# A change to a kernel

A Trainium2 kernel in raw Bass. Each change is traced through the code before it is run; then its result is given, and at the end why.

## The inputs

From the reference program:

~~~python
kernel_name = 'mk_conv_seq_d2_conv_nchw128_4f1c5e'
~~~

The reference program's inputs, by name, type and shape:

~~~text
x: float32 [4, 128, 64, 64]
L0_conv_norm_w: float32 [128]
L0_conv_norm_b: float32 [128]
L0_conv_qkv_w: float32 [384, 128]
L0_conv_qkv_b: float32 [384]
L0_conv_proj_w: float32 [128, 128]
L0_conv_proj_b: float32 [128]
L1_conv_w1: float32 [128, 128, 3, 3]
L1_conv_g1: float32 [128]
L1_conv_b1: float32 [128]
L1_conv_w_off: float32 [18, 128, 3, 3]
L1_conv_b_off: float32 [18]
L1_conv_w2: float32 [128, 128, 3, 3]
L1_conv_g2: float32 [128]
L1_conv_b2: float32 [128]
~~~

## The kernel

This version passes the check below. Parts that the changes do not touch are left out, as marked.

~~~python
import concourse.bass as bass
from concourse import mybir
from contextlib import ExitStack
F32 = mybir.dt.float32
F16 = mybir.dt.float16
I32 = mybir.dt.int32
ALU = mybir.AluOpType
ACT = mybir.ActivationFunctionType
AX = mybir.AxisListType
B, C, HH, WW = 4, 128, 64, 64
N = HH * WW
NG_SIZE = C // 32
EPS = 1e-5
NCH = N // 512
SBQ = 256
NSB = N // SBQ
UPS = 8
GPS = N // 256
LAG = 3
PSCALE = 2.0 ** 14
TAPS = 9
NOFF = 2 * TAPS
WIN = 6
BLOCKS = WIN // 2
UNITS = 3 * BLOCKS
REACH = float(WIN // 2 - 1)
SHIFTS = (HH + WIN - 1) // WIN
GAP = WIN * (SHIFTS + 1)
HALF_TILES = 16
XT_WINDOWS = 2 * HALF_TILES + WIN - 1
ROWS = 2 * WIN * SHIFTS + (B - 1) * (HH + GAP) + GAP + 32 + XT_WINDOWS
TOP = WIN // 2
OPEN = 32
W_QKV, W_PROJ = 0, 3 * C
W_1 = W_PROJ + C
W_2 = W_1 + TAPS * C
W_OFF = W_2 + TAPS * C
W_MM = W_OFF + TAPS * NOFF
V_NW, V_NB, V_BQ, V_BK, V_BV, V_BP, V_G1, V_B1, V_G2, V_B2 = range(W_MM, W_MM + 10)
W_BOFF = W_MM + 10
W_ALL = W_BOFF + NOFF
K_ID, K_GRP, K_ONE, K_YC = 0, 128, 256, 384
K_JH = K_YC + TAPS
K_YI = K_JH + WIN
K_ALL = K_YI + WW
GN_STEPS = 9
L1_VAR1, L1_AB1, L1_MAX, L1_GT, L1_FLAG, L1_VAR2, L1_AB2 = 2, 5, 9, 11, 14, 16, 19
def build(nc, x, weights, consts, out):
    x1_dram = nc.dram_tensor("x1_scratch", [B, C, N], F32, kind="Internal").ap()
    xt_dram = nc.dram_tensor("xt_scratch", [ROWS * WW, 2 * C], F16, kind="Internal").ap()
# ... lines 51 to 53 left out
    with ctx:
        def sem(name):
            return ctx.enter_context(nc.semaphore(name))
        def sb_in(scope, name, shape, dt):
            return scope.enter_context(nc.sbuf_tensor(name, shape, dt))
        WF = sb_in(ctx, "weights_f32", [128, W_ALL], F32)
        WH = sb_in(ctx, "weights_hi", [128, W_MM], F16)
        WL = sb_in(ctx, "weights_lo", [128, W_MM], F16)
        CN = sb_in(ctx, "constants", [128, K_ALL], F32)
        OW1 = sb_in(ctx, "offset_w_hi_lo", [128, TAPS, 2 * NOFF], F16)
        OW2 = sb_in(ctx, "offset_w_hi_zero", [128, TAPS, 2 * NOFF], F16)
        SM = sb_in(ctx, "small", [128, 64], F32)
        ZT = sb_in(ctx, "zeros_f16", [128, 768], F16)
        CNT = sb_in(ctx, "pass_counts", [1, 2], I32)
        ident = CN[:, K_ID:K_ID + 128]
        l0 = ExitStack()
        XIN = sb_in(l0, "x_image", [128, N], F32)
# ... lines 71 to 78 left out
        P = sb_in(l0, "probs", [128, 2, 2, N], F32)
# ... lines 80 to 83 left out
        XR = sb_in(l0, "x_residual", [128, 2, SBQ], F32)
        XO = sb_in(l0, "x1_out", [128, 2, SBQ], F32)
        NM = sb_in(l0, "neg_max", [128, 2, 2, 4], F32)
        NMF = sb_in(l0, "neg_max_row", [128, 2, 2, 1], F32)
        LS = sb_in(l0, "chunk_sums", [128, 2, 2, 4], F32)
        AL = sb_in(l0, "chunk_rescale", [128, 2, 2, 4], F32)
        BE = sb_in(l0, "chunk_factor", [128, 2, 2, 4], F32)
        TS = sb_in(l0, "sum_scratch", [128, 2, 2, 6], F32)
        GATE = sb_in(l0, "pool_gate", [128, 4], F32)
        ST6 = sb_in(l0, "gn_stats", [128, NCH, 6], F32)
        l0.close()
        l1 = ExitStack()
        Y = sb_in(l1, "y1_then_z", [128, B, N], F32)
        OFF = sb_in(l1, "offsets", [128, B * 32, NOFF], F32)
        PY = sb_in(l1, "sample_cols", [128, B * 32, TAPS], F32)
        BS = sb_in(l1, "bn_stats", [128, B * NCH, 6], F32)
        XS = sb_in(l1, "xt_stage", [128, 2, 4, 2 * C], F16)
        l1a = ExitStack()
        XC = sb_in(l1a, "x1_rows", [128, 4, 512], F32)
        PDh = sb_in(l1a, "padded_hi", [128, HH + 2, WW + 2], F16)
        PDl = sb_in(l1a, "padded_lo", [128, HH + 2, WW + 2], F16)
        HT = sb_in(l1a, "h1_rows", [128, 4, 512], F32)
        OE = sb_in(l1a, "offset_rows", [128, 2, 512], F32)
        OR = sb_in(l1a, "offset_parts", [128, B * 32, 2 * NOFF], F32)
        l1a.close()
        l1b = ExitStack()
        XT = sb_in(l1b, "xt_windows", [128, 2, 2, (XT_WINDOWS + 1) // 2, 2 * C], F16)
        HX = sb_in(l1b, "row_hats", [128, 2, HALF_TILES * TAPS, WIN], F32)
        DD = sb_in(l1b, "col_distance", [128, 2, TAPS, WW], F32)
        HY = sb_in(l1b, "col_hats", [128, 2, TAPS, WW], F32)
        SS = sb_in(l1b, "interp", [128, 2, TAPS, WIN, WW], F32)
        STh = sb_in(l1b, "interpT_hi", [128, 3, 384], F16)
        STl = sb_in(l1b, "interpT_lo", [128, 3, 384], F16)
        SOh = sb_in(l1b, "sampled_hi", [128, 3, 384], F16)
        SOl = sb_in(l1b, "sampled_lo", [128, 3, 384], F16)
        l1b.close()
        l1c = ExitStack()
        FX = sb_in(l1c, "final", [128, 4 * B, N // 4], F32)
        l1c.close()
        l1.close()
        PS = ctx.enter_context(nc.psum_tensor("psum", [128, 8, 512], F32))
        s_w = sem("weights_loaded")
        s_k = sem("constants_loaded")
        s_zf = sem("zero_rows_stored")
        s_open = sem("opened")
        s_set = sem("setup_steps")
        s_wh = sem("weights_hi_ready")
        s_ws = sem("weights_ready")
        s_bp = sem("bias_product")
        s_pz = sem("pool_cleared")
        s_x = sem("image_loaded")
        s_xr = [sem(f"residual_loaded{i}") for i in range(2)]
        s_xo = [sem(f"x1_stored{i}") for i in range(2)]
        s_xc = [sem(f"rows_loaded{i}") for i in range(4)]
        s_xs = [sem(f"xt_stored{i}") for i in range(2)]
        s_ld = [sem(f"windows_loaded{i}") for i in range(2)]
        s_fx = [sem(f"final_loaded{i}") for i in range(B)]
        s_fo = sem("final_stored")
        names = dict(
            gn="gn_steps", gp="gn_product", rs="gn_rstd", h32="h_affine", hh="h_hi_ready", hl="h_lo_ready",
            qkv="qkv_product", evh="qkv_hi_ready", evl="qkv_lo_ready",
            S="scores", mx="chunk_max", exp="chunk_exp", nm="row_max", al="rescale", bc="sum_steps",
            be="factor", pp="probs_scaled", T="probs_transposed", hi="probsT_hi_ready", lo="probsT_lo_ready",
            av="values", oh="attn_hi_ready", ol="attn_lo_ready", pj="projected", x1="x1_ready",
            chi="rows_hi_ready", clo="rows_lo_ready", cv="conv1", ye="y1_ready", bs="y1_stats",
            hA="h1_ready", hp="h1_split", of="offset_conv", oe="offset_rows_ready", ot="offset_transposed",
            oc="offset_copied", xt="h1_transposed", xth="h1T_hi_ready", xe="h1T_ready",
            hd="row_distance", hb="row_abs", hx="row_hats_ready", pq="interp_part_ready", dd="distance_ready", ab="distance_abs", hy="col_hat_ready", pr="interp_ready",
            tt="interp_transposed", th="interpT_hi_ready", tl="interpT_lo_ready", mm="sampled",
            xh="sampled_hi_ready", xl="sampled_lo_ready", c2="conv2", z="z_added", dsh="shift_steps",
            l1="bn_steps", l1p="bn_rstd", fl="flag_product", fz="z_cleared", fr="final_sum", fa="final_relu")
        s = {k: sem(v) for k, v in names.items()}
        def after(eng, key, count):
            eng.wait_ge(s[key], count + OPEN)
        def stored(eng, slot_sem, n):
            eng.wait_ge(slot_sem, n * 16 + OPEN)
        def vec(i):
            return WF[:, i:i + 1]
        block = ctx.enter_context(nc.Block())
        def product(eng, key, hid, q, tl, half, par, dx):
            after(eng, "hx", hid + 1)
            after(eng, "hy", q + 1)
            after(eng, "tt", (q - 1) * UNITS)
            hy = HY[:, par, 3 * dx:3 * dx + 3, None, :].to_broadcast([128, 3, WIN, WW])
            hx = HX[:, half, bass.ds(tl * TAPS + 3 * dx, 3), :].rearrange("p k j -> p (k j)")
            eng.tensor_tensor(SS[:, par, 3 * dx:3 * dx + 3, :, :], hy, hx[:, :, None].to_broadcast([128, 3 * WIN, WW]),
                              ALU.mult).then_inc(s[key], 1)
        @block.sync
        def _(sp):
# ... lines 173 to 177 left out
            for i in range(B + 1):
                r0 = i * (HH + GAP)
                dst = xt_dram[r0 * WW:(r0 + GAP) * WW, :].rearrange("(p a b) c -> p a (b c)", p=128, b=3)
                sp.dma_start(dst, ZT[:, None, :].to_broadcast([128, GAP * WW // 384, 768])).then_inc(s_zf, 16)
            def superblocks(b):
                with sp.Fori(0, NSB // 2) as t:
                    for par in range(2):
                        after(sp, "x1", b * NSB + t * 2 + (par - 1))
                        sp.dma_start(XR[:, par, :], x[b, :, bass.ds(t * (2 * SBQ) + par * SBQ, SBQ)]).then_inc(s_xr[par], 16)
                    for par in range(2):
                        after(sp, "x1", b * NSB + t * 2 + (par + 1))
                        sp.dma_start(x1_dram[b, :, bass.ds(t * (2 * SBQ) + par * SBQ, SBQ)], XO[:, par, :]).then_inc(s_xo[par], 16)
            with sp.Fori(0, B - 1) as b:
                after(sp, "hl", (b + 1) * NCH)
                sp.dma_start(XIN[:, :], x[b + 1]).then_inc(s_x, 16)
                superblocks(b)
            superblocks(B - 1)
            for par in range(2):
                stored(sp, s_xo[par], B * NSB // 2)
            with sp.Fori(0, B) as b:
                for rb in range(NCH):
                    after(sp, "clo", b * NCH + (rb - 3))
                    sp.dma_start(XC[:, rb % 4, :], x1_dram[b, :, 512 * rb:512 * rb + 512]).then_inc(s_xc[rb % 4], 16)
            with sp.Fori(0, B) as b:
                for rb in range(NCH):
                    after(sp, "xe", b * NCH + (rb + 1))
                    row = b * (HH + GAP) + (GAP + 8 * rb)
                    sp.dma_start(xt_dram[bass.ds(row * WW, 8 * WW), :].rearrange("(t p) c -> p t c", p=128),
                                 XS[:, rb % 2, :, :]).then_inc(s_xs[rb % 2], 16)
            for i in range(2):
                stored(sp, s_xs[i], B * NCH // 2)
            sp.wait_ge(s_zf, 16 * (B + 1))
            after(sp, "l1", L1_FLAG)
            npass = sp.value_load(CNT[0:1, 0:1], min_val=1, max_val=2 * SHIFTS + 1)
            first = sp.value_load(CNT[0:1, 1:2], min_val=0, max_val=SHIFTS)
            with sp.Fori(0, npass) as n:
                with sp.Fori(0, B) as b:
                    for half in range(2):
                        row = (n + first) * WIN + b * (HH + GAP) + (GAP - TOP + 32 * half - WIN * SHIFTS)
                        after(sp, "z", n * 128 + b * 32 + (half - 1) * HALF_TILES)
                        for odd in range(2):
                            for w0, w1 in ((0, 10), (10, XT_WINDOWS // 2 + 1 - odd)):
                                src = xt_dram[bass.ds((row + (odd + 2 * w0)) * WW, (w1 - w0) * 128), :]
                                sp.dma_start(XT[:, half, odd, w0:w1, :],
                                             src.rearrange("(w p) c -> p w c", p=128)).then_inc(s_ld[half], 16)
            for i in range(4 * B):
                if i == 0:
                    after(sp, "z", npass * 128 - HALF_TILES)
                if i == 4:
                    after(sp, "z", npass * 128)
                sp.dma_start(FX[:, i, :], x1_dram[i // 4, :, 1024 * (i % 4):1024 * (i % 4) + 1024]).then_inc(s_fx[i // 4], 16)
            for i in range(4 * B):
                after(sp, "fa", i + 1)
                sp.dma_start(out[i // 4, :, 1024 * (i % 4):1024 * (i % 4) + 1024], FX[:, i, :]).then_inc(s_fo, 16)
            sp.wait_ge(s_fo, 4 * B * 16)
        @block.gpsimd
        def _(po):
            for k in s:
                po.sem_inc(s[k], OPEN)
            for k in s_xo + s_xs:
                po.sem_inc(k, OPEN)
            po.sem_inc(s_open, 1)
            po.memset(ZT[:, :], 0.0).then_inc(s_pz, 1)
            po.memset(OW2[:, :, :], 0.0).then_inc(s_pz, 1)
            po.memset(SM[:, 0:1], -0.5).then_inc(s_pz, 1)
            po.memset(SM[:, 1:2], 1.0).then_inc(s_pz, 1)
            po.wait_ge(s_pz, 4)
            with po.Fori(0, B) as b:
                after(po, "gn", b * GN_STEPS + 6)
                po.tensor_tensor(SM[:, 8:9], SM[:, 7:8], SM[:, 0:1], ALU.pow).then_inc(s["rs"], 1)
                with po.Fori(0, NSB // 2) as t:
                    for par in range(2):
                        for i in range(2):
# ... lines 251 to 255 left out
                                pj = P[:, par, i, 1024 * j:1024 * j + 1024]
                                po.tensor_scalar(pj, pj, BE[:, par, i, j:j + 1], PSCALE, ALU.mult, ALU.mult).then_inc(s["pp"], 1)
            after(po, "x1", B * NSB)
            after(po, "pj", B * NSB)
            po.memset(OE[:, :, :], 0.0)
            for t in (PDh, PDl):
                po.memset(t[:, 0, :], 0.0)
                po.memset(t[:, HH + 1, :], 0.0)
                po.memset(t[:, 1:HH + 1, 0:1], 0.0)
                po.memset(t[:, 1:HH + 1, WW + 1:WW + 2], 0.0).then_inc(s_pz, 1)
            after(po, "l1", L1_VAR1)
            po.tensor_tensor(SM[:, 12:13], SM[:, 11:12], SM[:, 0:1], ALU.pow).then_inc(s["l1p"], 1)
            after(po, "hA", B * NCH)
            for b in range(B):
                po.memset(Y[:, b, :], 0.0).then_inc(s["fz"], 1)
            after(po, "l1", L1_FLAG)
            npass = po.value_load(CNT[0:1, 0:1], min_val=1, max_val=2 * SHIFTS + 1)
            def distance(q, tile, par):
                after(po, "hy", q - 1)
                py = PY[:, bass.ds(tile, 1), :].rearrange("p a k -> p (a k)")
                po.tensor_tensor(DD[:, par, :, :], CN[:, K_YI:K_YI + WW][:, None, :].to_broadcast([128, TAPS, WW]),
                                 py[:, :, None].to_broadcast([128, TAPS, WW]), ALU.subtract).then_inc(s["dd"], 1)
            def products(hid, q, tl, half, par):
                for dx in (1, 2):
                    product(po, "pq", hid, q, tl, half, par, dx)
            def row_distance(half, t0):
                po.tensor_tensor(HX[:, half, :, :].rearrange("p (t k) j -> p t k j", k=TAPS),
                                 CN[:, K_JH:K_JH + WIN][:, None, None, :].to_broadcast([128, HALF_TILES, TAPS, WIN]),
                                 OFF[:, bass.ds(t0, HALF_TILES), 0:TAPS][:, :, :, None].to_broadcast([128, HALF_TILES, TAPS, WIN]),
                                 ALU.subtract).then_inc(s["hd"], 1)
            with po.Fori(0, npass) as n:
                after(po, "pr", n * 128)
                row_distance(0, 0)
                distance(n * 128, 0, 0)
                distance(n * 128 + 1, 1, 1)
                def half_tiles(b, half, last):
                    hid, t0 = n * (2 * B) + b * 2 + half, b * 32 + half * HALF_TILES
                    q0 = n * 128 + t0
                    with po.Fori(0, HALF_TILES // 2 - 1) as u:
                        for par in range(2):
                            tl = u * 2 + par
# ... lines 297 to 310 left out
        def _(act):
            act.wait_ge(s_open, 1)
            act.wait_ge(s_set, 1)
            act.activation(WH[:, :], WF[:, 0:W_MM], ACT.Copy).then_inc(s_wh, 1)
            def unit(b, sb, par, k, older, scores, late, values):
                if late:
                    par_, sb_ = (par, sb) if k else (1 - par, sb - 1)
                    i, j = divmod((k - 1) % UPS, 4)
                    U = b * (NSB * UPS) + sb * UPS + (k - 1)
# ... lines 320 to 324 left out
                    if j == 3:
                        V = b * (2 * NSB) + sb_ * 2 + i
# ... lines 327 to 329 left out
                if values is not None:
                    back, g0 = values
                    for g in (g0, g0 + 1):
                        G = b * (NSB * GPS) + (sb - back) * GPS + g
                        after(act, "T", G + 1)
                        after(act, "av", G - 3)
                        act.activation(PTh[:, g % 4, :], PS[:, 4 + g % 2, :], ACT.Copy).then_inc(s["hi"], 1)
                    if g0 == 2 and older is not None:
                        attn_out(b, sb - 2, par)
            def attn_out(b, sb, par):
                after(act, "av", b * (NSB * GPS) + sb * GPS + GPS)
                act.activation(Oh[:, par, :], PS[:, 6 + par, 0:SBQ], ACT.Copy, scale=1.0 / PSCALE).then_inc(s["oh"], 1)
            def h_hi(b, c):
                if c == 0:
                    after(act, "qkv", b * 3 * NCH)
                after(act, "h32", b * NCH + (c + 1))
                act.activation(HNh[:, 512 * c:512 * c + 512], XIN[:, 512 * c:512 * c + 512], ACT.Copy).then_inc(s["hh"], 1)
            for c in range(NCH):
                h_hi(0, c)
            def image(b, more):
                after(act, "av", b * NSB * GPS)
                for u in range(3 * NCH):
# ... lines 352 to 354 left out
                    if kind == 2:
                        act.activation(dst, PS[:, u % 8, :], ACT.Copy).then_inc(s["evh"], 1)
                    else:
                        bias = SM[:, 2:3] if kind == 0 else vec(V_BK)
                        act.activation(dst, PS[:, u % 8, :], ACT.Identity, bias=bias).then_inc(s["evh"], 1)
                schedule(act, b, unit, next_norm(more, hi=lambda c: h_hi(b + 1, c)))
                attn_out(b, NSB - 1, (NSB - 1) % 2)
# ... lines 362 to 367 left out
            def conv1_out(m, bank):
                after(act, "cv", m + 1)
                act.activation(Y[:, :, :].rearrange("p b n -> p (b n)")[:, bass.ds(m * 512, 512)], PS[:, bank, :],
                               ACT.Copy).then_inc(s["ye"], 1)
            def conv1_image(b, first):
                for rb in range(NCH):
                    act.wait_ge(s_xc[rb % 4], (b * 2 + (rb // 4 + 1)) * 16)
                    after(act, "cv", b * NCH + (min(rb + 2, NCH) - NCH))
                    act.activation(PDh[:, 1 + 8 * rb:9 + 8 * rb, 1:WW + 1],
                                   XC[:, rb % 4, :].rearrange("p (r w) -> p r w", w=WW), ACT.Copy).then_inc(s["chi"], 1)
                    if rb >= 2 or not first:
                        conv1_out(b * NCH + (rb - 2), (rb - 2) % 4)
            conv1_image(0, True)
            with act.Fori(1, B) as b:
                conv1_image(b, False)
            for m in (B * NCH - 2, B * NCH - 1):
                conv1_out(m, m % 4)
            after(act, "l1", L1_AB1)
            after(act, "ye", B * NCH)
            def h1_staged(m, par):
                after(act, "xt", m + 1)
                act.wait_ge(s_xs[par], (m - par) * 8 + OPEN)
                src = PS[:, 4 + par, :].rearrange("p (t c) -> p t c", c=C)
                act.activation(XS[:, par, :, 0:C], src, ACT.Copy).then_inc(s["xth"], 1)
            def offset_rows(m, par):
                after(act, "of", m + 1)
                after(act, "ot", m - 1)
                act.activation(OE[0:2 * NOFF, par, :], PS[0:2 * NOFF, par, :], ACT.Copy).then_inc(s["oe"], 1)
            def offset_pixels(m, par):
                after(act, "ot", m + 1)
                src = PS[:, 2 + par, :].rearrange("p (t k) -> p t k", t=4)[:, :, 0:2 * NOFF]
                act.activation(OR[:, bass.ds(m * 4, 4), :], src, ACT.Copy).then_inc(s["oc"], 1)
            def offset_image(b, rbs, first):
                for rb in rbs:
                    n = b * NCH + rb
                    if rb < NCH:
                        after(act, "hp", n - 3)
                        after(act, "xt", n - 3)
                        ys = Y[:, bass.ds(b, 1), 512 * rb:512 * rb + 512].rearrange("p a n -> p (a n)")
                        act.activation(HT[:, rb % 4, :], ys, ACT.Relu, scale=SM[:, 13:14], bias=SM[:, 15:16]).then_inc(s["hA"], 1)
                    if rb < NCH + 2 and (rb >= 2 or not first):
                        h1_staged(n - 2, rb % 2)
                    if rb < NCH + 3 and (rb >= 3 or not first):
                        offset_rows(n - 3, (rb + 1) % 2)
                    if rb >= 4 or not first:
                        offset_pixels(n - 4, rb % 2)
            offset_image(0, range(NCH), True)
            with act.Fori(1, B) as b:
                offset_image(b, range(NCH), False)
            offset_image(B - 1, range(NCH, NCH + 4), False)
            after(act, "l1", L1_FLAG)
            after(act, "xe", B * NCH)
            npass = act.value_load(CNT[0:1, 0:1], min_val=1, max_val=2 * SHIFTS + 1)
            def sampled(q, dx):
                after(act, "mm", q * UNITS + (BLOCKS * dx + BLOCKS))
                after(act, "c2", q * 3 + (dx - 2))
                act.activation(SOh[:, dx, :], PS[:, 3 + dx, 0:384], ACT.Copy).then_inc(s["xh"], 1)
            def col_abs(q, par):
                after(act, "dd", q + 1)
                act.activation(DD[:, par, :, :], DD[:, par, :, :], ACT.Abs).then_inc(s["ab"], 1)
            def col_hat(q, par):
                after(act, "ab", q + 1)
                after(act, "pr", q - 1)
                after(act, "pq", q * 2 - 2)
                act.activation(HY[:, par, :, :], DD[:, par, :, :], ACT.Relu, scale=-1.0, bias=1.0).then_inc(s["hy"], 1)
            def row_abs(hid, half):
                after(act, "hd", hid + 1)
                act.activation(HX[:, half, :, :], HX[:, half, :, :], ACT.Abs, bias=SM[:, 31:32]).then_inc(s["hb"], 1)
            def row_hat(hid, half):
                after(act, "hb", hid + 1)
                act.activation(HX[:, half, :, :], HX[:, half, :, :], ACT.Relu, scale=-1.0, bias=1.0).then_inc(s["hx"], 1)
            with act.Fori(0, npass) as n:
                after(act, "dsh", n + B * NCH)
                row_abs(n * (2 * B), 0)
# ... lines 442 to 444 left out
                def tile(b, half, q, tl, par, cur, prev, nxt):
                    for v in range(UNITS):
                        if cur:
                            after(act, "tt", q * UNITS + (v + 1))
                            after(act, "mm", q * UNITS + (v - 2))
                            act.activation(STh[:, v % 3, :], PS[:, v % 3, 0:384], ACT.Copy).then_inc(s["th"], 1)
                        if nxt and v == 0:
                            col_abs(q + 1, 1 - par)
# ... lines 453 to 466 left out
        def _(ve):
            step = [0]
            def link(ins):
                step[0] += 1
                ins.then_inc(s_set, 1)
                ve.wait_ge(s_set, step[0])
# ... lines 473 to 487 left out
            def beta(b, sb, par, i):
                V = b * (2 * NSB) + sb * 2 + i
                after(ve, "al", V + 1)
                t = TS[:, par, i, :]
                ve.tensor_tensor(t[:, 0:4], AL[:, par, i, :], LS[:, par, i, :], ALU.mult).then_inc(s["bc"], 1)
                after(ve, "bc", V * 3 + 1)
                ve.reduce_sum(t[:, 4:5], t[:, 0:4], AX.X).then_inc(s["bc"], 1)
                after(ve, "bc", V * 3 + 2)
                ve.reciprocal(t[:, 5:6], t[:, 4:5]).then_inc(s["bc"], 1)
                after(ve, "bc", V * 3 + 3)
                ve.tensor_scalar(BE[:, par, i, :], AL[:, par, i, :], t[:, 5:6], None, ALU.mult).then_inc(s["be"], 1)
            def attn_out(b, sb, par):
                after(ve, "oh", b * NSB + sb + 1)
                ve.scalar_tensor_tensor(Ol[:, par, :], PS[:, 6 + par, 0:SBQ], 1.0 / PSCALE, Oh[:, par, :],
                                        ALU.mult, ALU.subtract).then_inc(s["ol"], 1)
            def x1_out(b, sb, half_sb, par):
                after(ve, "pj", b * NSB + sb + 1)
                ve.wait_ge(s_xr[par], (b * (NSB // 2) + half_sb + 1) * 16)
                stored(ve, s_xo[par], b * (NSB // 2) + half_sb)
                ve.scalar_tensor_tensor(XO[:, par, :], PS[:, 6 + par, SBQ:2 * SBQ], SM[:, 3:4], XR[:, par, :],
                                        ALU.add, ALU.add).then_inc(s["x1"], 1)
            def unit(b, sb, par, k, older, scores, late, values):
                if scores:
                    i, j = divmod(k, 4)
                    U = b * (NSB * UPS) + sb * UPS + k
# ... lines 513 to 518 left out
                if values is not None:
                    back, g0 = values
                    for g in (g0, g0 + 1):
                        G = b * (NSB * GPS) + (sb - back) * GPS + g
                        after(ve, "hi", G + 1)
                        ve.tensor_tensor(PTl[:, g % 4, :], PS[:, 4 + g % 2, :], PTh[:, g % 4, :], ALU.subtract).then_inc(s["lo"], 1)
                        if g == g0:
                            row_factors(b, sb, par, k, late)
# ... lines 527 to 532 left out
            def row_factors(b, sb, par, k, late):
                if late and k == 4:
                    beta(b, sb, par, 0)
                elif late and k == 0:
                    beta(b, sb - 1, 1 - par, 1)
            def gn_stats(b, c):
                if c == 0:
                    ve.wait_ge(s_x, b * 16 + 16)
                ins = ve.bn_stats(ST6[:, c, :], XIN[:, 512 * c:512 * c + 512])
                if c == NCH - 1:
                    ins.then_inc(s["gn"], 1)
            def gn_channel(b):
                g0 = b * GN_STEPS
                after(ve, "gn", g0 + 1)
                ve.tensor_copy(SM[:, 40:41], ST6[:, NCH - 1, 1:2])
                ve.bn_aggr(SM[:, 4:6], ST6[:, :, :].rearrange("p a b -> p (a b)")).then_inc(s["gn"], 1)
                after(ve, "gn", g0 + 2)
                ve.scalar_tensor_tensor(SM[:, 5:6], SM[:, 4:5], SM[:, 4:5], SM[:, 5:6], ALU.mult, ALU.add).then_inc(s["gn"], 1)
            def gn_group(b):
                g0 = b * GN_STEPS
                after(ve, "gp", b + 1)
                ve.tensor_copy(SM[:, 9:11], PS[:, 0, 0:2]).then_inc(s["gn"], 1)
                after(ve, "gn", g0 + 4)
                ve.scalar_tensor_tensor(SM[:, 6:7], SM[:, 9:10], SM[:, 9:10], SM[:, 10:11], ALU.mult, ALU.subtract).then_inc(s["gn"], 1)
                after(ve, "gn", g0 + 5)
                ve.tensor_scalar(SM[:, 7:8], SM[:, 6:7], -1.0, EPS, ALU.mult, ALU.add).then_inc(s["gn"], 1)
            def gn_affine(b):
                g0 = b * GN_STEPS
                after(ve, "rs", b + 1)
                ve.tensor_tensor(SM[:, 16:17], SM[:, 8:9], vec(V_NW), ALU.mult).then_inc(s["gn"], 1)
                after(ve, "gn", g0 + 7)
                ve.tensor_tensor(SM[:, 17:18], SM[:, 9:10], SM[:, 16:17], ALU.mult).then_inc(s["gn"], 1)
                after(ve, "gn", g0 + 8)
                ve.tensor_tensor(SM[:, 18:19], vec(V_NB), SM[:, 17:18], ALU.subtract).then_inc(s["gn"], 1)
                after(ve, "gn", g0 + 9)
            def h_affine(b, c):
                xc = XIN[:, 512 * c:512 * c + 512]
                ve.tensor_scalar(xc, xc, SM[:, 16:17], SM[:, 18:19], ALU.mult, ALU.add).then_inc(s["h32"], 1)
            def h_lo(b, c):
                after(ve, "hh", b * NCH + (c + 1))
                sl = slice(512 * c, 512 * c + 512)
                ve.tensor_tensor(HNl[:, sl], XIN[:, sl], HNh[:, sl], ALU.subtract).then_inc(s["hl"], 1)
            for c in range(NCH):
                gn_stats(0, c)
# ... lines 577 to 584 left out
            def image(b, more):
                for u in range(3 * NCH):
# ... lines 587 to 590 left out
                    if kind == 2:
                        ve.tensor_tensor(lo[:, sl], PS[:, u % 8, :], hi[:, sl], ALU.subtract).then_inc(s["evl"], 1)
                    else:
                        bias = SM[:, 2:3] if kind == 0 else vec(V_BK)
                        ve.scalar_tensor_tensor(lo[:, sl], PS[:, u % 8, :], bias, hi[:, sl], ALU.add, ALU.subtract).then_inc(s["evl"], 1)
                schedule(ve, b, unit, next_norm(more, stats=lambda c: gn_stats(b + 1, c), channel=lambda: gn_channel(b + 1),
                                                group=lambda: gn_group(b + 1), affine=lambda: gn_affine(b + 1),
# ... lines 598 to 604 left out
            def conv1_stats(m, bank):
                after(ve, "ye", m + 1)
                bs = BS[:, bass.ds(m, 1), :].rearrange("p a n -> p (a n)")
                ve.bn_stats(bs, PS[:, bank, :]).then_inc(s["bs"], 1)
            def conv1_image(b, first):
                for rb in range(NCH):
                    after(ve, "chi", b * NCH + (rb + 1))
                    w = (slice(None), slice(1 + 8 * rb, 9 + 8 * rb), slice(1, WW + 1))
                    ve.tensor_tensor(PDl[w], XC[:, rb % 4, :].rearrange("p (r w) -> p r w", w=WW), PDh[w],
                                     ALU.subtract).then_inc(s["clo"], 1)
                    if rb >= 2 or not first:
                        conv1_stats(b * NCH + (rb - 2), (rb - 2) % 4)
# ... lines 617 to 622 left out
            def l1(ins):
                lstep[0] += 1
                ins.then_inc(s["l1"], 1)
                after(ve, "l1", lstep[0])
            def norm(var_at, v0, gam, bet, sem_n):
                l1(ve.bn_aggr(SM[:, v0:v0 + 2], BS[:, :, :].rearrange("p a b -> p (a b)")))
                l1(ve.tensor_scalar(SM[:, v0 + 1:v0 + 2], SM[:, v0 + 1:v0 + 2], EPS, None, ALU.add))
                assert lstep[0] == var_at
                after(ve, "l1p", sem_n)
                l1(ve.tensor_tensor(SM[:, v0 + 3:v0 + 4], SM[:, v0 + 2:v0 + 3], gam, ALU.mult))
                l1(ve.tensor_tensor(SM[:, v0 + 4:v0 + 5], SM[:, v0:v0 + 1], SM[:, v0 + 3:v0 + 4], ALU.mult))
                l1(ve.tensor_tensor(SM[:, v0 + 5:v0 + 6], bet, SM[:, v0 + 4:v0 + 5], ALU.subtract))
            after(ve, "bs", B * NCH)
            norm(L1_VAR1, 10, vec(V_G1), vec(V_B1), 1)
            assert lstep[0] == L1_AB1
            def h1_split(b, rbs, first):
                for rb in rbs:
                    n = b * NCH + rb
                    if rb < NCH:
                        after(ve, "hA", n + 1)
                        after(ve, "of", b * NCH + (min(rb + 2, NCH) - NCH))
                        w = (slice(None), slice(1 + 8 * rb, 9 + 8 * rb), slice(1, WW + 1))
                        ht = HT[:, rb % 4, :].rearrange("p (r w) -> p r w", w=WW)
                        ve.tensor_copy(PDh[w], ht).then_inc(s["dsh"], 1)
                        after(ve, "dsh", n + 1)
                        ve.tensor_tensor(PDl[w], ht, PDh[w], ALU.subtract).then_inc(s["hp"], 1)
                    if rb >= 2 or not first:
                        after(ve, "xth", n - 1)
                        src = PS[:, 4 + rb % 2, :].rearrange("p (t c) -> p t c", c=C)
                        xs = XS[:, rb % 2, :, :]
                        ve.tensor_tensor(xs[:, :, C:2 * C], src, xs[:, :, 0:C], ALU.subtract).then_inc(s["xe"], 1)
            h1_split(0, range(NCH), True)
            with ve.Fori(1, B) as b:
                h1_split(b, range(NCH), False)
            h1_split(B - 1, range(NCH, NCH + 2), False)
            after(ve, "oc", B * NCH)
            boff = WF[:, W_BOFF:W_BOFF + NOFF][:, None, :].to_broadcast([128, B * 32, NOFF])
            l1(ve.tensor_tensor(OFF[:, :, :], OR[:, :, 0:NOFF], OR[:, :, NOFF:2 * NOFF], ALU.add))
            l1(ve.tensor_tensor(OFF[:, :, :], OFF[:, :, :], boff, ALU.add))
            yc = CN[:, K_YC:K_YC + TAPS][:, None, :].to_broadcast([128, B * 32, TAPS])
            l1(ve.tensor_tensor(PY[:, :, :], OFF[:, :, TAPS:NOFF], yc, ALU.add))
            l1(ve.tensor_reduce(SM[:, 28:29], OFF[:, :, 0:TAPS], AX.XY, ALU.max, apply_absolute_value=True))
            assert lstep[0] == L1_MAX
            after(ve, "fl", 1)
            l1(ve.tensor_reduce(SM[0:1, 29:30], PS[0:1, 6, 0:128], AX.X, ALU.max))
            l1(ve.tensor_scalar(SM[0:1, 30:31], SM[0:1, 29:30], REACH, None, ALU.is_gt))
            assert lstep[0] == L1_GT
# ... lines 670 to 676 left out
            def sampled_lo(q, dx):
                after(ve, "xh", q * 3 + (dx + 1))
                ve.tensor_tensor(SOl[:, dx, :], PS[:, 3 + dx, 0:384], SOh[:, dx, :], ALU.subtract).then_inc(s["xl"], 1)
            yflat = Y[:, :, :].rearrange("p b n -> p (b n)")
            with ve.Fori(0, npass) as n:
                def z_stats(chunk, tiles):
                    after(ve, "z", n * 128 + tiles)
                    bs = BS[:, bass.ds(chunk, 1), :].rearrange("p a n -> p (a n)")
                    ve.bn_stats(bs, yflat[:, bass.ds(chunk * 512, 512)]).then_inc(s["bs"], 1)
                def tile(b, half, q, tl, par, cur, prev, nxt):
                    t0 = b * 32 + half * HALF_TILES
                    c0 = b * NCH + half * (NCH // 2)
                    for v in range(UNITS):
                        if cur:
                            after(ve, "th", q * UNITS + (v + 1))
                            ve.tensor_tensor(STl[:, v % 3, :], PS[:, v % 3, 0:384], STh[:, v % 3, :],
                                             ALU.subtract).then_inc(s["tl"], 1)
                        if prev and v == 2:
                            sampled_lo(q - 1, 2)
# ... lines 696 to 726 left out
        def _(pe):
            def three(dst, lh, ll, rh, rl, start, stop):
                pe.matmul(dst, lh, rh, start=start, stop=False)
                pe.matmul(dst, lh, rl, start=False, stop=False)
                return pe.matmul(dst, ll, rh, start=False, stop=stop)
# ... lines 732 to 736 left out
            def project(b, sb, par):
                after(pe, "ol", b * NSB + sb + 1)
                wp = slice(W_PROJ, W_PROJ + C)
                three(PS[:, 6 + par, SBQ:2 * SBQ], WH[:, wp], WL[:, wp], Oh[:, par, :], Ol[:, par, :], True, True).then_inc(s["pj"], 1)
            def values(b, sb, par, g):
                G = b * (NSB * GPS) + sb * GPS + g
                after(pe, "lo", G + 1)
                if g == 0:
                    after(pe, "x1", b * NSB + sb - 1)
                for mm in range(2):
                    m = slice(256 * g + 128 * mm, 256 * g + 128 * mm + 128)
                    r = slice(256 * mm, 256 * mm + 256)
                    last = three(PS[:, 6 + par, 0:SBQ], Vh[:, m], Vl[:, m], PTh[:, g % 4, r], PTl[:, g % 4, r],
                                 g == 0 and mm == 0, g == GPS - 1 and mm == 1)
                last.then_inc(s["av"], 1)
            def transposes(b, sb, par, g):
                G = b * (NSB * GPS) + sb * GPS + g
                if g % 4 == 0:
                    after(pe, "pp", b * (NSB * UPS) + sb * UPS + (4 + g // 4 + 1))
                after(pe, "lo", G - 1)
                for mm in range(2):
                    for i in range(2):
                        m = 256 * g + 128 * mm
                        last = pe.transpose(PS[:, 4 + g % 2, 256 * mm + 128 * i:256 * mm + 128 * i + 128],
                                            P[:, par, i, m:m + 128], ident)
                last.then_inc(s["T"], 1)
            def unit(b, sb, par, k, older, scores, late, vals):
                if scores:
                    i, j = divmod(k, 4)
                    U = b * (NSB * UPS) + sb * UPS + k
                    after(pe, "exp", U - 1)
                    qs = bass.ds(sb * SBQ + 128 * i, 128)
                    for e in range(2):
                        dst = PS[:, 2 * (k % 2) + e, :]
                        ks = slice(1024 * j + 512 * e, 1024 * j + 512 * e + 512)
                        last = three(dst, Qh[:, qs], Ql[:, qs], Kh[:, ks], Kl[:, ks], True, True)
                    last.then_inc(s["S"], 1)
                if vals is not None:
                    back, g0 = vals
# ... lines 776 to 783 left out
            def group_means(b):
                after(pe, "exp", b * NSB * UPS)
                after(pe, "gn", b * GN_STEPS + 3)
                pe.matmul(PS[:, 0, 0:2], CN[:, K_GRP:K_GRP + 128], SM[:, 4:6], start=True, stop=True).then_inc(s["gp"], 1)
            group_means(0)
            def image(b, more):
                after(pe, "gn", b * GN_STEPS + 4)
                for u in range(3 * NCH):
# ... lines 792 to 804 left out
                    else:
                        w = slice(2 * C, 3 * C)
                        for i in range(4):
                            m = slice(512 * c + 128 * i, 512 * c + 128 * i + 128)
                            last = three(PS[:, u % 8, 128 * i:128 * i + 128], HNh[:, m], HNl[:, m], WH[:, w], WL[:, w], True, True)
                    last.then_inc(s["qkv"], 1)
                after(pe, "evl", (b + 1) * (3 * NCH))
                schedule(pe, b, unit, next_norm(more, means=lambda: group_means(b + 1)))
                for g in (GPS - 2, GPS - 1):
                    values(b, NSB - 1, (NSB - 1) % 2, g)
                project(b, NSB - 1, (NSB - 1) % 2)
            with pe.Fori(0, B - 1) as b:
                image(b, True)
            image(B - 1, False)
            after(pe, "x1", B * NSB)
            with pe.Fori(0, B) as b:
                for rb in range(NCH):
                    after(pe, "clo", b * NCH + min(rb + 2, NCH))
                    after(pe, "ye", b * NCH + (rb - 3))
                    after(pe, "bs", b * NCH + (rb - 3))
                    for k in range(TAPS):
                        dx, dy = divmod(k, 3)
                        w = slice(W_1 + k * C, W_1 + k * C + C)
                        win = (slice(None), slice(8 * rb + dx, 8 * rb + dx + 8), slice(dy, dy + WW))
                        last = three(PS[:, rb % 4, :].rearrange("p (r w) -> p r w", w=WW), WH[:, w], WL[:, w], PDh[win], PDl[win], k == 0, k == TAPS - 1)
                    last.then_inc(s["cv"], 1)
            after(pe, "ye", B * NCH)
            after(pe, "bs", B * NCH)
            def offset_image(b, rbs, first):
                for rb in rbs:
                    n = b * NCH + rb
                    if rb < NCH:
                        after(pe, "hA", n + 1)
                        after(pe, "xe", n - 1)
                        for t in range(4):
                            tt = slice(128 * t, 128 * t + 128)
                            last = pe.transpose(PS[:, 4 + rb % 2, tt], HT[:, rb % 4, tt], ident)
                        last.then_inc(s["xt"], 1)
                        after(pe, "hp", b * NCH + min(rb + 2, NCH))
                        after(pe, "oe", n - 1)
                        dst = PS[0:2 * NOFF, rb % 2, :].rearrange("p (r w) -> p r w", w=WW)
                        for k in range(TAPS):
                            dx, dy = divmod(k, 3)
                            win = (slice(None), slice(8 * rb + dx, 8 * rb + dx + 8), slice(dy, dy + WW))
                            pe.matmul(dst, OW1[:, k, :], PDh[win], start=k == 0, stop=False)
                            last = pe.matmul(dst, OW2[:, k, :], PDl[win], start=False, stop=k == TAPS - 1)
                        last.then_inc(s["of"], 1)
                    if rb >= 2 or not first:
                        after(pe, "oe", n - 1)
                        after(pe, "oc", n - 3)
                        for t in range(4):
                            tt = slice(128 * t, 128 * t + 128)
                            last = pe.transpose(PS[:, 2 + rb % 2, tt], OE[:, rb % 2, tt], ident)
                        last.then_inc(s["ot"], 1)
            offset_image(0, range(NCH), True)
            with pe.Fori(1, B) as b:
                offset_image(b, range(NCH), False)
            offset_image(B - 1, range(NCH, NCH + 2), False)
            after(pe, "l1", L1_MAX)
            pe.transpose(PS[0:1, 6, 0:128], SM[:, 28:29], ident).then_inc(s["fl"], 1)
            after(pe, "l1", L1_GT)
            pe.matmul(PS[:, 7, 0:1], CN[0:1, K_ONE:K_ONE + 128], SM[0:1, 30:31], start=True, stop=True).then_inc(s["fl"], 1)
            after(pe, "l1", L1_FLAG)
            npass = pe.value_load(CNT[0:1, 0:1], min_val=1, max_val=2 * SHIFTS + 1)
            def tr(q, par, v):
                dx, jb = divmod(v, BLOCKS)
                if v == 0:
                    after(pe, "pr", q + 1)
                elif jb == 0:
                    after(pe, "pq", q * 2 + dx)
                after(pe, "tl", q * UNITS + (v - 2))
                for dy in range(3):
                    last = pe.transpose(PS[:, v % 3, 128 * dy:128 * dy + 128],
                                        SS[:, par, 3 * dx + dy, 2 * jb:2 * jb + 2, :].rearrange("p j y -> p (j y)"), ident)
                last.then_inc(s["tt"], 1)
            def sample(q, tl, half, v):
                dx, jb = divmod(v, BLOCKS)
                after(pe, "tl", q * UNITS + (v + 1))
                if jb == 0:
                    after(pe, "xl", q * 3 + (dx - 2))
                w = bass.ds(tl + (dx // 2 + jb), 1)
                xh = XT[:, half, dx % 2, w, 0:C].rearrange("p a c -> p (a c)")
                xl = XT[:, half, dx % 2, w, C:2 * C].rearrange("p a c -> p (a c)")
                three(PS[:, 3 + dx, 0:384], xh, xl, STh[:, v % 3, :], STl[:, v % 3, :], jb == 0, jb == BLOCKS - 1).then_inc(s["mm"], 1)
            def conv2(q, par, dx):
                after(pe, "xl", q * 3 + (dx + 1))
                if dx == 0:
                    after(pe, "z", q - 1)
                for dy in range(3):
                    k = 3 * dx + dy
                    w = slice(W_2 + k * C, W_2 + k * C + C)
                    c = slice(128 * dy, 128 * dy + 128)
                    last = three(PS[:, 6 + par, 0:128], WH[:, w], WL[:, w], SOh[:, dx, c], SOl[:, dx, c], k == 0, k == TAPS - 1)
                last.then_inc(s["c2"], 1)
            with pe.Fori(0, npass) as n:
                def tile(b, half, q, tl, par, cur, prev, nxt):
# ... lines 901 to 915 left out
SEAM = 2
def halves(eng, half_tiles):
    with eng.Fori(0, B - 1) as b:
        half_tiles(b, 0, False)
        half_tiles(b, 1, False)
    half_tiles(B - 1, 0, False)
    half_tiles(B - 1, 1, True)
def half_images(eng, n, tile):
    tile(0, 0, n * 128, 0, 0, True, False, True)
    def half_tiles(b, half, last):
        q0 = n * 128 + b * 32 + half * HALF_TILES
        with eng.Fori(0, HALF_TILES // 2 - 1) as u:
            for par in (1, 0):
                tl = u * 2 + (2 - par)
                tile(b, half, q0 + tl, tl, par, True, True, True)
        tile(b, half, q0 + (HALF_TILES - 1), HALF_TILES - 1, 1, True, True, False if last else SEAM)
        if last:
            tile(b, half, q0 + HALF_TILES, HALF_TILES, 0, False, SEAM, False)
        else:
            tile(b + half, 1 - half, q0 + HALF_TILES, 0, 0, True, SEAM, True)
# ... lines 936 to 947 left out
        for name, first in (("h32", 5), ("hi", 6), ("lo", 7)):
# ... lines 949 to 953 left out
    def step(sb, par, older, static=None):
        for k in range(UPS):
            back = 1 if k >= LAG else 2
            g0 = 2 * ((k - LAG) % UPS)
            has = static is None or 0 <= static - back < NSB
            scores = static is None or static < NSB
            late = static is None or 0 < static * UPS + k <= NSB * UPS
            if scores or has or late:
                unit(b, sb, par, k, older, scores, late, (back, g0) if has else None)
            if static is not None:
                extra(static, k)
# ... lines 965 to 967 left out
        for par in range(2):
# ... lines 969 to 971 left out
def kernel(**inputs):
# ... lines 973 to 976 left out
    def taps(w):
        return w.reshape(w.shape[0], C, TAPS).transpose(1, 2, 0).reshape(C, -1)
# ... lines 979 to 993 left out
    aps = {k: nc.dram_tensor(k, v.shape, F32, kind="ExternalInput").ap() for k, v in arrays.items()}
    out = nc.dram_tensor("out", (B, C, HH, WW), F32, kind="ExternalOutput").ap()
# ... lines 996 to 999 left out
~~~

## The check

Each version is built for the chip and then run in the instruction-level simulator with its race detector on. The run must end, and the outputs must be finite and agree with the reference within bounds. A version can fail by a data race, a semaphore race, a deadlock, NaN or inf, wrong values, a read of memory that it has not written, or a refusal by the build. The simulator fills memory that was never written with NaN and refuses most reads of bytes that still belong to an earlier tile. The race detector takes semaphore waits and drains, with what follows from them, as order. Queue order serves between TensorE's matmuls and transposes, except in the row-tile case below; on another engine it does not order a compute instruction's write after an earlier compute instruction's read, whatever the distance. It also counts as data races, when nothing orders them, two engines on one PSUM bank and 32-partition quadrant, reads included; two matmuls from different row tiles of one tiling mode into one bank and quadrant; and two Pool instructions in which different Q7 cores both read or both write the same 16 partitions, the cores being counted from each operand's start partition. A wait on an engine's compute instruction covers its earlier compute instructions. Most reads of SBUF or PSUM bytes last written under another tensor's name are refused, padding included.

## Change 1, to the kernel above

~~~diff
--- before.py
+++ after.py
@@ -104,6 +104,7 @@
         PDl = sb_in(l1a, "padded_lo", [128, HH + 2, WW + 2], F16)
         HT = sb_in(l1a, "h1_rows", [128, 4, 512], F32)
         OE = sb_in(l1a, "offset_rows", [128, 2, 512], F32)
+        HC = sb_in(l1a, "h1_packed", [128, 2, 2, 512], F16)
         OR = sb_in(l1a, "offset_parts", [128, B * 32, 2 * NOFF], F32)
         l1a.close()
         l1b = ExitStack()
@@ -136,6 +137,7 @@
         s_xo = [sem(f"x1_stored{i}") for i in range(2)]
         s_xc = [sem(f"rows_loaded{i}") for i in range(4)]
         s_xs = [sem(f"xt_stored{i}") for i in range(2)]
+        s_tr = [sem(f"h1_transposed{i}") for i in range(2)]
         s_ld = [sem(f"windows_loaded{i}") for i in range(2)]
         s_fx = [sem(f"final_loaded{i}") for i in range(B)]
         s_fo = sem("final_stored")
@@ -147,7 +149,7 @@
             av="values", oh="attn_hi_ready", ol="attn_lo_ready", pj="projected", x1="x1_ready",
             chi="rows_hi_ready", clo="rows_lo_ready", cv="conv1", ye="y1_ready", bs="y1_stats",
             hA="h1_ready", hp="h1_split", of="offset_conv", oe="offset_rows_ready", ot="offset_transposed",
-            oc="offset_copied", xt="h1_transposed", xth="h1T_hi_ready", xe="h1T_ready",
+            oc="offset_copied", hc="h1_packed_ready",
             hd="row_distance", hb="row_abs", hx="row_hats_ready", pq="interp_part_ready", dd="distance_ready", ab="distance_abs", hy="col_hat_ready", pr="interp_ready",
             tt="interp_transposed", th="interpT_hi_ready", tl="interpT_lo_ready", mm="sampled",
             xh="sampled_hi_ready", xl="sampled_lo_ready", c2="conv2", z="z_added", dsh="shift_steps",
@@ -198,12 +200,17 @@
                 for rb in range(NCH):
                     after(sp, "clo", b * NCH + (rb - 3))
                     sp.dma_start(XC[:, rb % 4, :], x1_dram[b, :, 512 * rb:512 * rb + 512]).then_inc(s_xc[rb % 4], 16)
-            with sp.Fori(0, B) as b:
+            for b in range(B):
                 for rb in range(NCH):
-                    after(sp, "xe", b * NCH + (rb + 1))
+                    par = rb % 2
+                    stored(sp, s_xs[par], b * (NCH // 2) + rb // 2)
+                    for e in range(2):
+                        after(sp, "hc", (b * NCH + rb) * 2 + (e + 1))
+                        sp.dma_start_transpose(XS[:, par, :, e * C:e * C + C], HC[:, par, e, :]).then_inc(s_tr[par], 16)
+                    sp.wait_ge(s_tr[par], (b * (NCH // 2) + (rb // 2 + 1)) * 32 + OPEN)
                     row = b * (HH + GAP) + (GAP + 8 * rb)
                     sp.dma_start(xt_dram[bass.ds(row * WW, 8 * WW), :].rearrange("(t p) c -> p t c", p=128),
-                                 XS[:, rb % 2, :, :]).then_inc(s_xs[rb % 2], 16)
+                                 XS[:, par, :, :]).then_inc(s_xs[par], 16)
             for i in range(2):
                 stored(sp, s_xs[i], B * NCH // 2)
             sp.wait_ge(s_zf, 16 * (B + 1))
@@ -234,7 +241,7 @@
         def _(po):
             for k in s:
                 po.sem_inc(s[k], OPEN)
-            for k in s_xo + s_xs:
+            for k in s_xo + s_xs + s_tr:
                 po.sem_inc(k, OPEN)
             po.sem_inc(s_open, 1)
             po.memset(ZT[:, :], 0.0).then_inc(s_pz, 1)
@@ -265,9 +272,19 @@
                 po.memset(t[:, 1:HH + 1, WW + 1:WW + 2], 0.0).then_inc(s_pz, 1)
             after(po, "l1", L1_VAR1)
             po.tensor_tensor(SM[:, 12:13], SM[:, 11:12], SM[:, 0:1], ALU.pow).then_inc(s["l1p"], 1)
-            after(po, "hA", B * NCH)
+            for b in range(B):
+                for rb in range(NCH):
+                    n = b * NCH + rb
+                    w = (slice(None), slice(1 + 8 * rb, 9 + 8 * rb), slice(1, WW + 1))
+                    after(po, "hp", n + 1)
+                    po.wait_ge(s_tr[rb % 2], (b * (NCH // 2) + rb // 2) * 32 + OPEN)
+                    for e, src in enumerate((PDh, PDl)):
+                        dst = HC[:, rb % 2, e, :].rearrange("p (r w) -> p r w", w=WW)
+                        po.tensor_copy(dst, src[w]).then_inc(s["hc"], 1)
             for b in range(B):
                 po.memset(Y[:, b, :], 0.0).then_inc(s["fz"], 1)
+            for i in range(2):
+                po.wait_ge(s_tr[i], B * NCH * 16 + OPEN)
             after(po, "l1", L1_FLAG)
             npass = po.value_load(CNT[0:1, 0:1], min_val=1, max_val=2 * SHIFTS + 1)
             def distance(q, tile, par):
@@ -384,11 +401,6 @@
                 conv1_out(m, m % 4)
             after(act, "l1", L1_AB1)
             after(act, "ye", B * NCH)
-            def h1_staged(m, par):
-                after(act, "xt", m + 1)
-                act.wait_ge(s_xs[par], (m - par) * 8 + OPEN)
-                src = PS[:, 4 + par, :].rearrange("p (t c) -> p t c", c=C)
-                act.activation(XS[:, par, :, 0:C], src, ACT.Copy).then_inc(s["xth"], 1)
             def offset_rows(m, par):
                 after(act, "of", m + 1)
                 after(act, "ot", m - 1)
@@ -402,11 +414,8 @@
                     n = b * NCH + rb
                     if rb < NCH:
                         after(act, "hp", n - 3)
-                        after(act, "xt", n - 3)
                         ys = Y[:, bass.ds(b, 1), 512 * rb:512 * rb + 512].rearrange("p a n -> p (a n)")
                         act.activation(HT[:, rb % 4, :], ys, ACT.Relu, scale=SM[:, 13:14], bias=SM[:, 15:16]).then_inc(s["hA"], 1)
-                    if rb < NCH + 2 and (rb >= 2 or not first):
-                        h1_staged(n - 2, rb % 2)
                     if rb < NCH + 3 and (rb >= 3 or not first):
                         offset_rows(n - 3, (rb + 1) % 2)
                     if rb >= 4 or not first:
@@ -416,7 +425,6 @@
                 offset_image(b, range(NCH), False)
             offset_image(B - 1, range(NCH, NCH + 4), False)
             after(act, "l1", L1_FLAG)
-            after(act, "xe", B * NCH)
             npass = act.value_load(CNT[0:1, 0:1], min_val=1, max_val=2 * SHIFTS + 1)
             def sampled(q, dx):
                 after(act, "mm", q * UNITS + (BLOCKS * dx + BLOCKS))
@@ -643,18 +651,13 @@
                         after(ve, "of", b * NCH + (min(rb + 2, NCH) - NCH))
                         w = (slice(None), slice(1 + 8 * rb, 9 + 8 * rb), slice(1, WW + 1))
                         ht = HT[:, rb % 4, :].rearrange("p (r w) -> p r w", w=WW)
+                        after(ve, "hc", n * 2 - (2 * NCH - 2))
                         ve.tensor_copy(PDh[w], ht).then_inc(s["dsh"], 1)
                         after(ve, "dsh", n + 1)
                         ve.tensor_tensor(PDl[w], ht, PDh[w], ALU.subtract).then_inc(s["hp"], 1)
-                    if rb >= 2 or not first:
-                        after(ve, "xth", n - 1)
-                        src = PS[:, 4 + rb % 2, :].rearrange("p (t c) -> p t c", c=C)
-                        xs = XS[:, rb % 2, :, :]
-                        ve.tensor_tensor(xs[:, :, C:2 * C], src, xs[:, :, 0:C], ALU.subtract).then_inc(s["xe"], 1)
             h1_split(0, range(NCH), True)
             with ve.Fori(1, B) as b:
                 h1_split(b, range(NCH), False)
-            h1_split(B - 1, range(NCH, NCH + 2), False)
             after(ve, "oc", B * NCH)
             boff = WF[:, W_BOFF:W_BOFF + NOFF][:, None, :].to_broadcast([128, B * 32, NOFF])
             l1(ve.tensor_tensor(OFF[:, :, :], OR[:, :, 0:NOFF], OR[:, :, NOFF:2 * NOFF], ALU.add))
@@ -834,12 +837,6 @@
                 for rb in rbs:
                     n = b * NCH + rb
                     if rb < NCH:
-                        after(pe, "hA", n + 1)
-                        after(pe, "xe", n - 1)
-                        for t in range(4):
-                            tt = slice(128 * t, 128 * t + 128)
-                            last = pe.transpose(PS[:, 4 + rb % 2, tt], HT[:, rb % 4, tt], ident)
-                        last.then_inc(s["xt"], 1)
                         after(pe, "hp", b * NCH + min(rb + 2, NCH))
                         after(pe, "oe", n - 1)
                         dst = PS[0:2 * NOFF, rb % 2, :].rearrange("p (r w) -> p r w", w=WW)
~~~

### Trace

**Step 1, the diff by hunk.**
- HC `[128, 2, 2, 512]` F16 is added between OE and OR in scope l1a.
- `s_tr[0..1]` is added.
- Names `xt`, `xth`, `xe` go and `hc` comes.
- SP: the store loop is unrolled. Per block it does two `dma_start_transpose` HC → XS, a wait on `s_tr`, then the store.
- Pool opens `s_tr` by OPEN.
- Pool: 32 blocks of two copies, PDh/PDl → HC. The wait on `hA` goes, and a final wait on `s_tr` comes.
- ACT: `h1_staged` (banks 4, 5 → XS) goes, with the waits on `xt` and the final `xe`.
- DVE: a wait on `hc` before the PDh write. The `xs` low-part subtraction and its tail go.
- PE: the HT transposes into banks 4 and 5 go, with the waits on `hA` and `xe`.

**Step 2, space and overlays.** l1a in bytes: XC 8192, PDh 8712, PDl 8712, HT 8192, OE 4096, HC 4096, OR 18432; sum 60432. l1b: XT 38912, HX 6912, DD 4608, HY 4608, SS 27648, ST/SO 9216; sum 91904. The scope maximum stays l1b, so the footprint does not grow. Semaphores: three removed, three added.

**Step 3, HC counts on Pool.** NCH = 8, B = 4. Block n waits `after(po, "hp", n + 1)` and `s_tr[rb % 2] >= (b*4 + rb//2)*32 + OPEN`. n=0 and n=1 wait for 0 (+32). n=2 waits for 32, both transposes of block 0. b=2, rb=5 waits for 10*32 = 320; blocks of that parity before it number 8+2 = 10. n=31 waits for 15*32 = 480. So HC slot n%2 is rewritten only after both reads of block n-2.

**Step 4, SP counts.** Transpose e waits `hc >= 2n + e + 1`; Pool's first copy gives 2n+1, its second 2n+2. XS slot: `stored(sp, s_xs[par], b*4 + rb//2)` asks that all earlier stores of that slot have landed: 0 for n=0, 1 for n=2, 15 for n=31. After both transposes the wait is `(b*4 + rb//2 + 1)*32 + OPEN`: 32 at n=0, 512 at n=31. Two DMAs share one semaphore; could a partial count pass? Waits are only at multiples of 32, the whole pair's sum, and the next pair on that parity is issued after SP's own wait. The Trainium skill's page "DMA: Bandwidth & Descriptors" warns of counts filled by a later DMA; no later one is in flight here. Pool's wait for the same totals also precedes the copies that permit the next pair. No semaphore race.

**Step 5, PDh/PDl overwritten under Pool's reads?** DVE at n waits `hc >= 2n - 14`. n=8 asks 2, both copies of block 0; n=15 asks 16, block 7; n=31 asks 48, block 23. That is exactly block n-8, the previous owner of those rows. For n=0 the threshold is 32-14 = 18, met by the opening. The PE halo reads keep their `of` wait. Closed by `after(ve, "hc", n * 2 - (2 * NCH - 2))`.

**Step 6, does Pool read finished PDh and PDl?** `hp` is incremented by the PDl subtraction, issued after `after(ve, "dsh", n + 1)`, so the PDh copy is complete too. The borders lie outside `w`. All operands begin at partition 0, so each Q7 core handles its own partitions, with no cross-core overlap.

**Step 7, HT.** ACT writes slot n%4 after `hp >= n-3`, the DVE readers of block n-4. PE's transposes were the other reader, and they are gone; the dropped `xt` wait guarded only them.

**Step 8, Y cleared too early?** Pool dropped `after(po, "hA", B * NCH)` before `po.memset(Y...)`. Its last loop trip waits `hp >= 32`, and DVE's block 31 waited `hA >= 32`. ACT's last Y read therefore precedes the memset.

**Step 9, HC bytes reused in l1b.** HC lies at l1a offset 37904–42000; XT covers up to 38912 and HX 38912–45824. XT loads are issued by SP after its own `s_tr` waits. HX is written by Pool after `s_tr >= 512 + OPEN` on both. OR, at 42000–60432, falls under HX, DD, HY and SS; DVE reads OR before L1_FLAG, and Pool waits L1_FLAG. PDh and PDl under XT: Pool's reads precede `hc`, awaited by SP; PE's precede `of`→`oe`→`ot`→`oc`→`l1`.

**Step 10, ACT's dropped `xe`.** Its later printed writes are STh (offset 82688 up, beyond l1a), HX after `hd`, DD after `dd`, HY after `ab`, and SOh. The `dd` and `hd` increments follow Pool's waits. Nothing exposed.

**Step 11, PE and PSUM.** Banks 0 and 1 are guarded by `oe >= n-1`, banks 2 and 3 by `oc >= n-3`. Banks 4 and 5 are now idle until `sample`, after L1_FLAG. `hp` implies `hA`. DVE no longer touches PSUM in this phase, so fewer bank conflicts are possible.

**Step 12, a cycle?** DVE n needs Pool n-8; Pool n-8 needs `hp` of n-8 and SP's transposes of n-10; SP needs Pool and its own stores. All edges go backward. Pool's `s_tr` tail needs only SP. SP reaches the loop after the XC loads, which depend on conv1 alone. No cycle in the printed lines.

**Step 13, values.** Input is `[c, 512]`; output `[p, t, c]` should be in[c, 128t+p], as the PE transposes gave. High in 0:C is f16(h), low in C:2C is f16(h - high), the same roundings as before. The SP store then reads XS unchanged in layout.

**Step 14, legality.** The dtype is 2-byte, 128 partitions are a multiple of 16, the destination is SBUF, the queue is SP (HWDGE), and there is one transpose stream. The same DMA page also asks for 32-byte alignment. Offsets inside XS (256, 512, 2048) and HC (1024, 2048) are multiples of 32. The bases: PDh + PDl is 17424 bytes, 16 mod 32, so HC's base depends on whether the allocator pads, and XS follows WF (12024) and others of odd sizes. The Trainium skill does not say how this allocator pads, nor whether the builder takes the 3-D destination. A risk remains, not a finding.

**Step 15, omitted lines.** Parts of half_tiles, image, kernel, next_norm, schedule, tile and unit are not visible; the printed lines keep no use of `xt`, `xth` or `xe`.

**Step 16, weighing.** No race, stale read or cycle turned up. The riskiest new access is Pool's read of PDh/PDl against DVE's next-image overwrite, closed by the `hc` wait in step 5. The remaining doubt is a build refusal of the transposing DMA over alignment or shape. The forecast is that it passes.

Verdict before the run: it passes the check (chance of passing: 77 in 100).

### Result

The version passed the check. It also gave the right result on a Trainium2 chip.

## Why change 1 passed

A near version failed with a data race:

~~~text
RaceCondition: Single-core race (core 0)
WRITE(row_hats) without proper synchronization with prior op READ(h1_packed) that updates h1_transposed0 to 528, but this WRITE only waited on h1_transposed0 >= 512. The prior op is SDMA packets on HWDGE queue of SP (qSPDynamicHW) engines 0,1,2,3,4,5,6,7,8,9,10,11,12,13,14,15 (#261 on engine 0).
Prior Instruction I-423 :  SP DmaTransposeAnt wait:S[h1_packed_ready]>=R[SP_tmp_420] out=[dt.float16@xt_stage_set:[[2048, 128], [256, 4], [1, 128]]] in=[dt.float16@h1_packed_set:[[2048, 128], [1, 512]]] tile_src_rows=16 tile_src_cols=128  update:S[h1_transposed0]+=16
[cut]
~~~

From that version to this one:

~~~diff
--- before.py
+++ after.py
@@ -201,5 +201,5 @@
                     after(sp, "clo", b * NCH + (rb - 3))
                     sp.dma_start(XC[:, rb % 4, :], x1_dram[b, :, 512 * rb:512 * rb + 512]).then_inc(s_xc[rb % 4], 16)
-            with sp.Fori(0, B) as b:
+            for b in range(B):
                 for rb in range(NCH):
                     par = rb % 2
@@ -273,5 +273,5 @@
             after(po, "l1", L1_VAR1)
             po.tensor_tensor(SM[:, 12:13], SM[:, 11:12], SM[:, 0:1], ALU.pow).then_inc(s["l1p"], 1)
-            with po.Fori(0, B) as b:
+            for b in range(B):
                 for rb in range(NCH):
                     n = b * NCH + rb
@@ -284,4 +284,6 @@
             for b in range(B):
                 po.memset(Y[:, b, :], 0.0).then_inc(s["fz"], 1)
+            for i in range(2):
+                po.wait_ge(s_tr[i], B * NCH * 16 + OPEN)
             after(po, "l1", L1_FLAG)
             npass = po.value_load(CNT[0:1, 0:1], min_val=1, max_val=2 * SHIFTS + 1)
~~~

The weak place is the end of the block loop, where scope l1b reuses HC's bytes. Pool's `row_distance(0, 0)` writes HX (38912–45824 by the shapes) over HC (37904–42000), which SP's transposing DMAs read. The loop's own waits cover only block n-2: block 30 waits `(3*4 + 3)*32 + OPEN` = 512 on `s_tr[0]`. Block 30's own two transposes raise it later, to 528 and 544.

The wait on L1_FLAG does not help, since DVE waits on `hc` and never on `s_tr`. SP's own wait for block 30 orders SP's later work, and in the near version Pool waits for none of that before the HX write. What closes it is `po.wait_ge(s_tr[i], B * NCH * 16 + OPEN)`, 544 on both parities, placed before the HX write.

The near version lacked that loop. It also ran SP's and Pool's block loops as `Fori`, with the same wait counts; unrolling them does not add the missing wait. Its message names exactly this: WRITE(row_hats) against READ(h1_packed), the read "updates h1_transposed0 to 528", the write "only waited on h1_transposed0 >= 512". By the shapes, without padding, the first half of slot 0 ends at 38928, 16 bytes into HX.

The deciding rule comes from the check and the message: the reuse needs a wait that covers the DMA's completion. The DMA skill page agrees that only the full count means the data has landed.

The trace in hindsight. The forecast was right. Step 9 decided it: it places HC under HX and cites Pool's `s_tr >= 512 + OPEN` on both parities, 544: the full 16 blocks of 32 plus OPEN. Step 16 named another access as riskiest, Pool's PDh/PDl read, which `after(ve, "hc", n * 2 - (2 * NCH - 2))` does close; the near version shows the HC tail was the place that broke. Step 15 left omitted lines unread. Step 14's doubts, base alignment and the 3-D transpose destination, are settled by the pass and the correct chip result.

To carry over. When a ring buffer read by DMA shares bytes with a later scope, check that the later writer waits for the last transfers' full count; the loop's slot-reuse waits stop one ring depth short.
